# A change to a kernel

A Trainium2 kernel in raw Bass. Each change is traced through the code before it is run; then its result is given, and at the end why.

## The inputs

From the reference program:

~~~python
kernel_name = 'mk_gnn_preln_d2_gnn_r8_4f386d'
_drawn_inputs = setup_inputs
def setup_inputs(seed: int=0):
    np.random.seed(seed)
    _w = jnp.asarray
    def _rec_inputs():
        import jax
        import jax.numpy as jnp
        _gk = jax.random.key(seed)
        x = -0.0005121 + 1.001 * jax.random.normal(jax.random.fold_in(_gk, 1), (12500, 32), jnp.float32)
        src = jax.random.randint(jax.random.fold_in(_gk, 2), (400000,), 0, 12500, jnp.int32)
        dst = jax.random.randint(jax.random.fold_in(_gk, 3), (400000,), 0, 12500, jnp.int32)
        _o = jnp.argsort(dst, stable=True)
        src = src[_o]
        dst = dst[_o]
        edge_attr_32 = -9.77346e-05 + 0.999888 * jax.random.normal(jax.random.fold_in(_gk, 12), (400000, 32), jnp.float32)
        node_vec1 = jax.random.uniform(jax.random.fold_in(_gk, 13), (12500, 1), jnp.float32, 0.0, 0.999991)
        node_vec1_n2 = jax.random.uniform(jax.random.fold_in(_gk, 14), (12500, 1), jnp.float32, 0.0, 0.999991)
        return (x, src, dst, edge_attr_32, node_vec1, node_vec1_n2)
    x, src, dst, edge_attr_32, node_vec1, node_vec1_n2 = _rec_inputs()
    def _L0_gnn_setup():
        import jax, jax.numpy as jnp
        import numpy as np
        N_NODES = 12500
        N_EDGES = 200000
        D_FEAT = 32
        key = jax.random.key(seed)
        k1, k2, k3, k4, k5 = jax.random.split(key, 5)
        src_feats = jax.random.normal(k1, (N_NODES, D_FEAT), dtype=jnp.float32)
        cj = jax.random.uniform(k2, (N_NODES, 1), dtype=jnp.float32)
        ci = jax.random.uniform(k3, (N_NODES, 1), dtype=jnp.float32)
        src_idx = jax.random.randint(k4, (N_EDGES,), 0, N_NODES, dtype=jnp.int32)
        dst_idx = jax.random.randint(k5, (N_EDGES,), 0, N_NODES, dtype=jnp.int32)
        return {'src_feats': src_feats, 'cj': cj, 'ci': ci, 'src_idx': src_idx, 'dst_idx': dst_idx}
    _L0_gnn_all = _L0_gnn_setup()
    _L0_gnn_in = {k: v for k, v in _L0_gnn_all.items() if k in ()}
    del _L0_gnn_all
    def _L1_gnn_setup():
        import jax, jax.numpy as jnp
        import numpy as np
        N_NODES = 6250
        N_EDGES = 200000
        D_FEAT = 32
        key = jax.random.key(seed)
        k1, k2, k3, k4 = jax.random.split(key, 4)
        node_feat = jax.random.normal(k1, (N_NODES, D_FEAT), dtype=jnp.float32)
        edge_feat = jax.random.normal(k2, (N_EDGES, D_FEAT), dtype=jnp.float32)
        eps = jnp.zeros((1,), dtype=jnp.float32)
        src = jax.random.randint(k3, (N_EDGES,), 0, N_NODES, dtype=jnp.int64)
        dst = jax.random.randint(k4, (N_EDGES,), 0, N_NODES, dtype=jnp.int64)
        return {'node_feat': node_feat, 'edge_feat': edge_feat, 'eps': eps, 'src': src, 'dst': dst}
    _L1_gnn_all = _L1_gnn_setup()
    _L1_gnn_in = {k: v for k, v in _L1_gnn_all.items() if k in ('eps',)}
    del _L1_gnn_all
    return {'x': x, 'src': src, 'dst': dst, 'edge_attr_32': edge_attr_32, 'node_vec1': node_vec1, 'node_vec1_n2': node_vec1_n2, 'L1_gnn_eps': _L1_gnn_in['eps']}
def setup_inputs(seed=0):
    import zlib
    import numpy as np
    out = dict(_drawn_inputs(seed))
    spreads = {}
    factors = {}
    for name, (base, spread) in spreads.items():
        noise = np.random.default_rng([zlib.crc32(name.encode()), seed]).standard_normal(out[name].shape)
        drawn = base * np.exp(spread * noise) if base else spread * noise
        out[name] = jnp.asarray(drawn.astype(out[name].dtype))
    for name, factor in factors.items():
        out[name] = (out[name] * factor).astype(out[name].dtype)
    return out
~~~

## The kernel

This version passes the check below. Parts that the changes do not touch are left out, as marked.

~~~python
import concourse.bass as bass
from concourse import mybir
from contextlib import ExitStack
F32 = mybir.dt.float32
I32 = mybir.dt.int32
F16 = mybir.dt.float16
BF16 = mybir.dt.bfloat16
ALU = mybir.AluOpType
ACT = mybir.ActivationFunctionType
AX = mybir.AxisListType.X
LN_EPS = 1e-5
def gnn_two_layers(nc, x, src, dst, edge_attr, node_vec1, node_vec1_n2, eps, out):
    N, F = x.shape
    E = src.shape[0]
    P = 128
    TILES = 25
    PT = [5, 4]
    PTMAX = max(PT)
    GT = [TILES - n for n in PT]
    SUPER = P * TILES
    NS = E // SUPER
    SLOTS = 2
    assert E == NS * SUPER and NS % SLOTS == 1 and 3 < NS <= P
    WINDOW = 128
    NP = 125
    C = N // NP
    CHUNKS = 4
    CC = C // CHUNKS
    assert N == NP * C and C == CHUNKS * CC
    WINDOWS = -(-N // WINDOW)
    ACC = N + WINDOW
    LAYERS = 2
    S = 3
    J = 5
    G = C // J
    GC = CC // J
    assert C == G * J and CC == GC * J
    WIDE = F * S * J
    BATCH = 4
    ACT_BATCHES = 2
    DVE_BATCHES = G // BATCH - ACT_BATCHES
    DVE_GROUPS = DVE_BATCHES * BATCH
    assert G % BATCH == 0
    MIDDLE = G // 2
    ROUND = 1.5 * 2.0 ** 23
    LOADS = [1, 2]
    def done(s):
        return s + SLOTS + 1
    def whole(s):
        return isinstance(s, int) and s in (0, NS - 1)
    def gathers(s, slot, use):
        if slot == 1:
            return 16 * GT[1] * (use + 1)
        return 16 * (TILES + GT[0] * use + (TILES - GT[0] if whole(s) and s > 0 else 0))
    def freed(s):
        return s + 1
    src_v = src.rearrange("(r j) -> r j", j=TILES)
# ... lines 58 to 64 left out
    tables = [nc.dram_tensor(f"table{l}", (N, F), F32, kind="Internal").ap() for l in range(LAYERS)]
    tables_v = [t.rearrange("(p c) f -> p c f", c=C) for t in tables]
    ctx = ExitStack()
    with ctx:
        def sb(name, shape, dt=F32):
            return ctx.enter_context(nc.sbuf_tensor(name, shape, dt))
        def pb(name, shape, dt=F32):
            return ctx.enter_context(nc.psum_tensor(name, shape, dt))
        def sem(name):
            return ctx.enter_context(nc.semaphore(name))
# ... lines 75 to 77 left out
        iota_sb = sb("iota_sb", [P, WINDOW])
        window_start = sb("window_start", [P, WINDOWS])
        group_key = sb("group_key", [NP, G])
        less_group_key = sb("less_group_key", [NP, G])
        one = sb("one", [P, 1])
# ... lines 83 to 95 left out
        parts = sb("parts", [NP, G * WIDE], BF16)
        parts_v = parts[:].rearrange("p (g f s j) -> p g j f s", f=F, s=S, j=J)
        src_key = sb("src_key", [P, NS * PTMAX], F16)
        member = sb("member", [P, NS * PTMAX, J], BF16)
        key = sb("key", [P, NS, TILES])
        dst_all = key[:].bitcast(I32)
        base = sb("base", [P, NS])
# ... lines 103 to 107 left out
        rows = sb("rows", [P, SLOTS, TILES, F])
        attr = sb("attr", [P, SLOTS, TILES, F])
        message_room = sb("message", [P, SLOTS * TILES * F * S], BF16)
        message = message_room[:].rearrange("p (a e s) -> p a e s", a=SLOTS, s=S)
        src_onehot = [sb(f"src_onehot{k}", [NP, G, PT[k] * P], BF16) for k in range(SLOTS)]
        pieces = src_onehot[0][:].rearrange("p g e -> p (g e)").bitcast(F32).rearrange("p (k c f) -> p k c f", c=CC, f=F)
        product = [pieces[:, k, :, :] for k in range(CHUNKS)]
        squares = [pieces[:, CHUNKS + k, :, :] for k in range(CHUNKS)]
        pieces = message_room[0:NP, :].bitcast(F32).rearrange("p (k n) -> p k n", n=CC * F)
        left_over = [pieces[:, k, :].rearrange("p (g j f) -> p g j f", j=J, f=F) for k in range(3)]
        key_copy = sb("key_copy", [NP, PTMAX * P], F16)
        picked = sb("picked", [P, PTMAX * WIDE], BF16)
        dst_onehot = sb("dst_onehot", [P, SLOTS, TILES, WINDOW], BF16)
        room = dst_onehot[:].rearrange("p a b c -> p (a b c)").bitcast(F32)
        EDGES = NS * PTMAX
        row_of, col_of, group_of, scaled = (room[:, k * EDGES:(k + 1) * EDGES] for k in range(4))
# ... lines 124 to 133 left out
        BANK = 512
        candidates = pb("candidates", [P, PTMAX, BANK])
        agg_ps = pb("agg_ps", [P, BANK])
        agg = agg_ps[0:F * S, 0:WINDOW]
        joined = agg_ps[0:F, WINDOW:2 * WINDOW]
        key_banks = [pb(f"key_rows{k}", [P, 2 * BANK], F16) for k in range(SLOTS)]
        key_rows = [key_banks[k][0:NP, 0:PT[k] * P] for k in range(SLOTS)]
        iota = key_banks[1][:, 2 * (BANK - WINDOW):].bitcast(F32)
        low_ps, high_ps = (agg_ps[0:NS, k * P:(k + 1) * P] for k in range(2))
        spread_ps = [agg_ps[:, 2 * P + k * NS:2 * P + (k + 1) * NS] for k in range(2)]
        def nodes_in(k):
            pair = candidates[0:NP, 2 * (k % 2):2 * (k % 2) + 2, :].rearrange("p b n -> p (b n)")
            return pair[:, 0:CC * F].rearrange("p (c f) -> p c f", f=F)
        def per_layer(name):
            return [sem(f"{name}{l}") for l in range(LAYERS)]
        def per_slot(name):
            return [[sem(f"{name}{l}_{k}") for k in range(SLOTS)] for l in range(LAYERS)]
# ... lines 151 to 170 left out
        parts_ready = sem("parts_ready")
# ... lines 172 to 177 left out
        loaded = per_slot("loaded")
        gathered = per_slot("gathered")
        key_rows_ready = per_layer("key_rows_ready")
        src_onehot_ready = per_layer("src_onehot_ready")
        act_onehot_ready = per_layer("act_onehot_ready")
        key_copied = per_layer("key_copied")
        distance_ready = per_layer("distance_ready")
        candidates_ready = per_layer("candidates_ready")
        picked_ready = per_layer("picked_ready")
        rows_ready = per_layer("rows_ready")
        rows_added = sem("rows_added")
        message1_ready = per_layer("message1_ready")
# ... lines 190 to 217 left out
        def chunk(k):
            return slice(k * CC, (k + 1) * CC)
        HELPED = CHUNKS - 1
        def center(eng, k):
            return eng.tensor_tensor(centered[:, chunk(k), :], xs[:, chunk(k), :], per_node(mean, k), ALU.subtract)
        def add_product(eng, k):
            return eng.tensor_tensor(xs[:, chunk(k), :], xs[:, chunk(k), :], product[k], ALU.add)
        def per_node(t, k):
            return t[:, chunk(k)].unsqueeze(2).to_broadcast([NP, CC, F])
        def edge_rows(s):
            return bass.ds(s * P, P)
        def over_supertiles(eng, step):
            step(0, 0, 0, 2)
            with eng.Fori(0, (NS - 3) // 2) as i:
                step(2 * i + 1, 1, i, 2)
                step(2 * i + 2, 0, i + 1, 2)
            step(NS - 2, 1, (NS - 3) // 2, 1)
            step(NS - 1, 0, (NS - 1) // 2, 0)
        def spread_beyond(eng):
            eng.wait_ge(flag_ready, 1)
            return eng.value_load(any_beyond_i[0:1, 0:1], min_val=0, max_val=1)
        def summed(l, slot):
            return (rows if l == 0 else attr)[:, slot, :, :].rearrange("p j f -> p (j f)")
        @block.sync
        def _(sp):
# ... lines 243 to 245 left out
            sp.dma_start(ci[:], ci_v).then_inc(small_loaded, 16)
            sp.dma_start(eps_in[:], eps.partition_broadcast(NP)).then_inc(small_loaded, 16)
            sp.dma_start(src_pe, src_pv[:, :, TILES - PTMAX:TILES]).then_inc(src_pe_loaded, 16)
            def load(l, s, slot, landed):
                sp.dma_start(src_i[:, slot, :], src_v[edge_rows(s), :]).then_inc(landed, 16)
                if l == 1:
                    sp.dma_start(attr[:, slot, :, :].rearrange("p j f -> p (j f)"),
                                 attr_v[edge_rows(s), :]).then_inc(landed, 16)
            for l in range(LAYERS):
                def step(s, slot, use, left):
                    sp.wait_ge(messages_ready[l], freed(s))
                    load(l, s, slot, loaded[l][slot])
                over_supertiles(sp, step)
# ... lines 259 to 265 left out
        def _(pool):
            pool.memset(zero[:], 0.0).then_inc(ln_eps_ready, 1)
            pool.memset(ln_eps[:], LN_EPS).then_inc(ln_eps_ready, 1)
            pool.memset(ident[:], 0.0).then_inc(pool_steps, 1)
# ... lines 270 to 287 left out
            def gather(l, slot, tiles, landed):
                pool.sem_inc(gathers_begun, 1)
                for j in range(tiles):
                    pool.indirect_dma_start(
                        rows[:, slot, j, :], None, tables[l],
                        bass.IndirectOffsetOnAxis(ap=src_i[:, slot, j:j + 1], axis=0),
                    ).then_inc(landed, 16)
            for l in range(LAYERS):
                for k in range(HELPED):
                    if l == 1:
                        pool.wait_ge(product_ready, k + 1)
                        add_product(pool, k).then_inc(x1_ready, 1)
                    pool.wait_ge(mean_ready, l * HELPED + k + 1)
                    center(pool, k).then_inc(centered_ready, 1)
                def step(s, slot, use, left):
                    pool.wait_ge(loaded[l][slot], 16 * LOADS[l] * (use + 1))
                    pool.wait_ge(messages_ready[l], freed(s))
                    pool.wait_ge(table_stored[l], 16 * CHUNKS)
                    gather(l, slot, TILES if whole(s) else GT[slot], gathered[l][slot])
                over_supertiles(pool, step)
                with pool.If(spread_beyond(pool) > 0):
                    with pool.Fori(0, NS) as s:
                        pool.wait_ge(far_loaded[l], 16 * LOADS[l] * (s + 1))
                        gather(l, 0, TILES, far_gathered[l])
        @block.scalar
        def _(act):
            act.wait_ge(ln_eps_ready, 2)
            act.wait_ge(consts_ready, 7)
            def square(l, k):
                if k < HELPED:
                    act.wait_ge(centered_ready, l * HELPED + k + 1)
                else:
                    act.wait_ge(last_centered, l + 1)
                nc.scalar.activation(squares[k], centered[:, chunk(k), :], ACT.Square).then_inc(squares_ready, 1)
            def table_part1(l, k):
                for g in range(k * GC, (k + 1) * GC):
                    last = nc.scalar.activation(parts_v[:, g, :, :, 0], centered[:, g * J:(g + 1) * J, :], ACT.Copy)
                last.then_inc(part1_ready, 1)
            def deviation(l, k):
                act.wait_ge(var_ready, l * CHUNKS + k + 1)
                nc.scalar.activation(std[:, chunk(k)], sumsq[:, chunk(k)], ACT.Sqrt, bias=ln_eps[0:NP, 0:1],
                                     scale=1.0 / F).then_inc(std_ready, 1)
            def first_part(l, slot, ready):
                nc.scalar.activation(message[:, slot, :, 0], summed(l, slot),
                                     ACT.Copy if l == 0 else ACT.Relu).then_inc(ready, 1)
            def second_part(l, slot, ready):
                nc.scalar.activation(message[:, slot, :, 1], summed(l, slot), ACT.Copy).then_inc(ready, 1)
            for l in range(LAYERS):
                def store_table(k):
                    act.wait_ge(table_ready, l * CHUNKS + k + 1)
                    act.dma_start(tables_v[l][:, chunk(k), :], centered[:, chunk(k), :]).then_inc(table_stored[l], 16)
                for i in range(CHUNKS + 3):
                    if 0 <= i - 2 < CHUNKS:
# ... lines 341 to 345 left out
                if l == 0:
                    act.dma_start(dst_all, dst_pv).then_inc(dst_loaded, 16)
                for k in range(CHUNKS):
                    table_part1(l, k)
                def src_onehots(n, slot):
                    act.wait_ge(key_copied[l], n)
                    for b in range(ACT_BATCHES):
                        groups = range(DVE_GROUPS + b * BATCH, DVE_GROUPS + (b + 1) * BATCH)
                        for g in groups:
                            last = nc.scalar.activation(src_onehot[slot][:, g, :], key_copy[:, 0:PT[slot] * P], ACT.Abs,
                                                        bias=less_group_key[:, g:g + 1])
                        last.then_inc(distance_ready[l], 1)
                        act.wait_ge(distance_ready[l], (n - 1) * ACT_BATCHES + b + 1)
                        for g in groups:
                            last = nc.scalar.activation(src_onehot[slot][:, g, :], src_onehot[slot][:, g, :], ACT.Relu,
                                                        bias=one[0:NP, 0:1], scale=-1.0)
                        last.then_inc(act_onehot_ready[l], 1)
                if l == 1:
                    act.wait_ge(nodes_ready, CHUNKS)
                def copy_window(s):
                    act.wait_ge(agg_ready[l], s + 1)
                    nc.scalar.activation(window_sums[:], agg, ACT.Copy).then_inc(agg_copied[l], 1)
                nc.scalar.activation(acc[:], zero[0:F, 0:1].to_broadcast([F, ACC]), ACT.Copy).then_inc(acc_zeroed, 1)
                def step(s, slot, use, left):
                    if left == 2:
                        if not whole(s):
                            act.wait_ge(messages_ready[l], done(s - 1))
                        src_onehots(s + 1, 1 - slot)
                    if not (isinstance(s, int) and s == 0):
                        copy_window(s - 1)
                    if isinstance(s, int) and s == 0:
                        act.wait_ge(parts_ready, (l + 1) * CHUNKS)
                    if l == 0:
                        act.wait_ge(gathered[l][slot], gathers(s, slot, use))
                        if not whole(s):
                            act.wait_ge(rows_ready[l], s)
                    else:
                        act.wait_ge(rows_added, s + 1)
                    first_part(l, slot, message1_ready[l])
                    act.wait_ge(message1_left[l], s + 1)
                    second_part(l, slot, message2_ready[l])
                over_supertiles(act, step)
# ... lines 388 to 402 left out
        def _(pe):
            def search_windows():
                pe.wait_ge(ends_ready, 2)
                for k, turned in enumerate((low_ps, high_ps)):
                    nc.tensor.transpose(turned, ends[:, k, :], ident[:]).then_inc(ends_turned, 1)
                pe.wait_ge(spread_ready, 2)
                for k in range(2):
                    nc.tensor.matmul(spread_ps[k], spread[:, k, :], ident[0:NS, 0:NS], start=True,
                                     stop=True).then_inc(base_spread, 1)
            def products(slot, finished):
                for j in range(TILES):
                    last = nc.tensor.matmul(agg, message[:, slot, j * F:(j + 1) * F, :].rearrange("p f s -> p (f s)"),
                                            dst_onehot[:, slot, j, :], start=(j == 0), stop=(j == TILES - 1))
                last.then_inc(finished, 1)
            for l in range(LAYERS):
                def keys(s, slot):
                    for t in range(PT[slot]):
                        column = src_key[:, bass.ds(s * PTMAX + PTMAX - PT[slot] + t, 1)].to_broadcast([P, NP])
                        last = nc.tensor.transpose(key_rows[slot][:, t * P:(t + 1) * P], column, ident16[:])
                    last.then_inc(key_rows_ready[l], 1)
                def join_window(s):
                    pe.wait_ge(agg_copied[l], s + 1)
                    nc.tensor.matmul(joined, join[:], window_sums[:], start=True, stop=True).then_inc(joined_ready[l], 1)
                def candidate_rows(n, slot, between=None):
                    for g in range(G):
                        if isinstance(n, int) and n == 1 and g % GC == 0:
                            pe.wait_ge(parts_ready, l * CHUNKS + g // GC + 1)
                        if g % BATCH == 0 and g < DVE_GROUPS:
                            pe.wait_ge(src_onehot_ready[l], (n - 1) * DVE_BATCHES + g // BATCH + 1)
                        elif g % BATCH == 0:
                            pe.wait_ge(act_onehot_ready[l], (n - 1) * ACT_BATCHES + g // BATCH - DVE_BATCHES + 1)
                        for t in range(PT[slot]):
                            last = nc.tensor.matmul(candidates[:, t, 0:WIDE], src_onehot[slot][:, g, t * P:(t + 1) * P],
                                                    parts[:, g * WIDE:(g + 1) * WIDE], start=(g == 0), stop=(g == G - 1))
                        if between is not None and g == BATCH - 1:
                            join_window(between)
                    last.then_inc(candidates_ready[l], 1)
                pe.wait_ge(src_key_ready, 2)
                if l == 1:
                    pe.wait_ge(product_ready, CHUNKS)
                keys(1, 1)
                def step(s, slot, use, left):
                    first = isinstance(s, int) and s == 0
                    if left == 2:
                        keys(s + 2, slot)
                        if not first:
                            pe.wait_ge(picked_ready[l], s)
                        candidate_rows(s + 1, 1 - slot, None if first else s - 1)
                    else:
                        join_window(s - 1)
                    if first and l == 0:
                        search_windows()
                    pe.wait_ge(messages_ready[l], done(s))
                    products(slot, agg_ready[l])
                over_supertiles(pe, step)
                join_window(NS - 1)
                with pe.If(spread_beyond(pe) > 0):
                    with pe.Fori(0, NS) as s:
                        with pe.Fori(0, WINDOWS) as w:
                            pe.wait_ge(far_messages[l], s + 1)
                            pe.wait_ge(far_onehot[l], s * WINDOWS + w + 1)
                            pe.wait_ge(far_added[l], s * WINDOWS + w + 1)
# ... lines 465 to 477 left out
        def _(dve):
            steps = [0]
            def link(ins):
                steps[0] += 1
                ins.then_inc(dve_steps, 1)
                dve.wait_ge(dve_steps, steps[0])
# ... lines 484 to 491 left out
            def sum_squares(l, k):
                dve.wait_ge(squares_ready, l * CHUNKS + k + 1)
                nc.vector.reduce_sum(sumsq[:, chunk(k)], squares[k], AX).then_inc(var_ready, 1)
            def table_rows(l, k):
                dve.wait_ge(std_ready, l * CHUNKS + k + 1)
                link(nc.vector.reciprocal(rstd[:, chunk(k)], std[:, chunk(k)]))
                if l == 0:
                    link(nc.vector.tensor_tensor(rstd[:, chunk(k)], rstd[:, chunk(k)], cj[:, chunk(k)], ALU.mult))
                nc.vector.scalar_tensor_tensor(centered[:, chunk(k), :], centered[:, chunk(k), :], 0.0,
                                               per_node(rstd, k), ALU.max, ALU.mult).then_inc(table_ready, 1)
# ... lines 502 to 527 left out
            dve.wait_ge(src_pe_loaded, 16)
            src_flat = src_pe.rearrange("p s t -> p (s t)")
            link(nc.vector.tensor_scalar(scaled, src_flat, 1.0 / C, 0.5 / C - 0.5, ALU.mult, ALU.add))
            link(nc.vector.tensor_scalar(row_of, scaled, ROUND, ROUND, ALU.add, ALU.subtract))
            link(nc.vector.scalar_tensor_tensor(col_of, row_of, -float(C), src_flat, ALU.mult, ALU.add))
            link(nc.vector.tensor_scalar(scaled, col_of, 1.0 / J, 0.5 / J - 0.5, ALU.mult, ALU.add))
            link(nc.vector.tensor_scalar(group_of, scaled, ROUND, ROUND, ALU.add, ALU.subtract))
            link(nc.vector.scalar_tensor_tensor(col_of, group_of, -float(J), col_of, ALU.mult, ALU.add))
            link(nc.vector.tensor_scalar(group_of, group_of, float(P), -float(MIDDLE * P), ALU.mult, ALU.add))
            nc.vector.tensor_tensor(src_key[:], group_of, row_of, ALU.add).then_inc(src_key_ready, 1)
            def search_windows():
                dve.wait_ge(dst_loaded, 16)
                nc.vector.tensor_reduce(ends[:, 0, :], dst_all, AX, ALU.min).then_inc(ends_ready, 1)
                nc.vector.tensor_reduce(ends[:, 1, :], dst_all, AX, ALU.max).then_inc(ends_ready, 1)
                link(nc.vector.tensor_tensor(
                    member[:], iota_sb[:, 0:J].unsqueeze(1).to_broadcast([P, EDGES, J]),
                    col_of.unsqueeze(2).to_broadcast([P, EDGES, J]), ALU.is_equal))
                dve.wait_ge(ends_turned, 2)
                link(nc.vector.tensor_reduce(ends_of[:, 0:1], low_ps, AX, ALU.min))
                link(nc.vector.tensor_reduce(ends_of[:, 1:2], high_ps, AX, ALU.max))
                link(nc.vector.tensor_tensor(span, ends_of[:, 1:2], ends_of[:, 0:1], ALU.subtract))
                link(nc.vector.tensor_scalar(beyond, span, float(WINDOW), None, ALU.is_ge))
                nc.vector.tensor_copy(spread[:, 0, :], ends_of[:, 0:1].to_broadcast([NS, P])).then_inc(spread_ready, 1)
                nc.vector.tensor_copy(spread[:, 1, :], beyond.to_broadcast([NS, P])).then_inc(spread_ready, 1)
            def place_windows():
                dve.wait_ge(base_spread, 2)
                link(nc.vector.tensor_copy(base[:], spread_ps[0]))
                link(nc.vector.tensor_copy(base_i[:], spread_ps[0]))
                link(nc.vector.reduce_max(any_beyond[:], spread_ps[1], AX))
                nc.vector.tensor_copy(any_beyond_i[:], any_beyond[:]).then_inc(flag_ready, 1)
                link(nc.vector.tensor_scalar(base1[:], base[:], 1.0, None, ALU.add))
            def window_keys(some):
                n = len(range(NS)[some])
                link(nc.vector.tensor_tensor(key[:, some, :], dst_all[:, some, :],
                                             base[:, some].unsqueeze(2).to_broadcast([P, n, TILES]), ALU.subtract))
            for l in range(LAYERS):
                def src_onehots(n, slot):
                    dve.wait_ge(key_rows_ready[l], n)
                    if not isinstance(n, int):
                        dve.wait_ge(distance_ready[l], (n - 1) * ACT_BATCHES)
                    nc.vector.tensor_copy(key_copy[:, 0:PT[slot] * P], key_rows[slot]).then_inc(key_copied[l], 1)
                    for g in range(DVE_GROUPS):
                        one = nc.vector.tensor_scalar(src_onehot[slot][:, g, :], key_rows[slot], group_key[:, g:g + 1],
                                                      None, ALU.is_equal)
                        if g % BATCH == BATCH - 1:
                            one.then_inc(src_onehot_ready[l], 1)
                def dst_onehots(slot, keys):
                    return nc.vector.tensor_tensor(
                        dst_onehot[:, slot, :, :], iota.unsqueeze(1).to_broadcast([P, TILES, WINDOW]),
                        keys.unsqueeze(2).to_broadcast([P, TILES, WINDOW]), ALU.is_equal)
                def add_rows(slot, added):
                    nc.vector.tensor_tensor(attr[:, slot, :, :], attr[:, slot, :, :], rows[:, slot, :, :],
                                            ALU.add).then_inc(added, 1)
                def after_first_part(slot, ready):
                    if l == 0:
                        nc.vector.tensor_tensor(summed(l, slot), summed(l, slot), message[:, slot, :, 0],
                                                ALU.subtract).then_inc(ready, 1)
                    else:
                        nc.vector.scalar_tensor_tensor(summed(l, slot), summed(l, slot), 0.0, message[:, slot, :, 0],
                                                       ALU.max, ALU.subtract).then_inc(ready, 1)
                def third_part(slot, ready):
                    nc.vector.tensor_tensor(message[:, slot, :, 2], summed(l, slot), message[:, slot, :, 1],
                                            ALU.subtract).then_inc(ready, 1)
                def add_window(s):
                    first = dve.value_load(base_i[0:1, bass.ds(s, 1)], min_val=0, max_val=N - 1)
                    dve.wait_ge(joined_ready[l], s + 1)
                    dve.wait_ge(acc_added[l], s + 1)
                    window = acc[:, bass.ds(first, WINDOW)]
                    nc.vector.tensor_tensor(window, window, joined, ALU.add).then_inc(acc_added[l], 1)
                table_parts(l, 0)
                src_onehots(1, 1)
# ... lines 599 to 603 left out
                    window_keys(slice(0, 1))
                dve.wait_ge(acc_zeroed, l + 1)
                dve.sem_inc(acc_added[l], 1)
                def step(s, slot, use, left):
                    first = isinstance(s, int) and s == 0
                    if left == 2 and not first:
                        src_onehots(s + 1, 1 - slot)
                    def edge_windows():
                        if slot == 1 and left == 2:
                            dve.wait_ge(key_rows_ready[l], s + 2)
                        dst_onehots(slot, key[:, bass.ds(s, 1), :].rearrange("p o j -> p (o j)"))
                    if whole(s):
                        edge_windows()
                    else:
                        dve.wait_ge(candidates_ready[l], s)
                        n = PT[slot]
                        nc.vector.tensor_tensor(
                            picked[:, 0:n * WIDE].rearrange("p (t q j) -> p t q j", t=n, j=J),
                            candidates[:, 0:n, 0:WIDE].rearrange("p t (q j) -> p t q j", j=J),
                            member[:, bass.ds(s * PTMAX + PTMAX - n, n), :].unsqueeze(2).to_broadcast([P, n, F * S, J]),
                            ALU.mult).then_inc(picked_ready[l], 1)
                        dve.wait_ge(picked_ready[l], s)
                        nc.vector.reduce_sum(rows[:, slot, GT[slot]:TILES, :],
                                             picked[:, 0:n * WIDE].rearrange("p (t f k) -> p t f k", t=n, f=F),
                                             AX).then_inc(rows_ready[l], 1)
                    if l == 1:
                        if not whole(s):
                            dve.wait_ge(rows_ready[l], s)
                        dve.wait_ge(gathered[l][slot], gathers(s, slot, use))
                        dve.wait_ge(loaded[l][slot], 16 * LOADS[l] * (use + 1))
                        add_rows(slot, rows_added)
                    if not whole(s):
                        edge_windows()
                    dve.wait_ge(message1_ready[l], s + 1)
                    after_first_part(slot, message1_left[l])
                    if not first:
                        add_window(s - 1)
                    dve.wait_ge(message2_ready[l], s + 1)
                    third_part(slot, messages_ready[l])
                    if first and l == 0:
                        window_keys(slice(1, NS))
                    elif first:
                        link(nc.vector.scalar_tensor_tensor(xs[:], centered[:], eps1[:, 0:1], xs[:], ALU.mult, ALU.add))
# ... lines 647 to 681 left out
                def read_nodes(k):
                    dve.wait_ge(nodes_ready, l * CHUNKS + k + 1)
# ... lines 684 to 707 left out
_INS = ['x', 'src', 'dst', 'edge_attr_32', 'node_vec1', 'node_vec1_n2', 'L1_gnn_eps']
def kernel(**inputs):
# ... lines 710 to 714 left out
    for name in _INS:
        a = np.ascontiguousarray(inputs[name])
        arrays[f"in_{name}"] = a
        args.append(nc.dram_tensor(f"in_{name}", a.shape, mybir.dt.from_np(a.dtype), kind="ExternalInput").ap())
    out = nc.dram_tensor("out", inputs['x'].shape, F32, kind="ExternalOutput").ap()
# ... lines 720 to 723 left out
~~~

## The check

Each version is built for the chip and then run in the instruction-level simulator with its race detector on. The run must end, and the outputs must be finite and agree with the reference within bounds. A version can fail by a data race, a semaphore race, a deadlock, NaN or inf, wrong values, a read of memory that it has not written, or a refusal by the build. The simulator fills memory that was never written with NaN and refuses most reads of bytes that still belong to an earlier tile.

## Change 1, to the kernel above

~~~diff
--- before.py
+++ after.py
@@ -14,13 +14,15 @@
     E = src.shape[0]
     P = 128
     TILES = 25
-    PT = [5, 4]
+    PT = [5, 5, 5, 4]
+    ROUND = len(PT)
     PTMAX = max(PT)
+    EARLY = 3
     GT = [TILES - n for n in PT]
     SUPER = P * TILES
     NS = E // SUPER
     SLOTS = 2
-    assert E == NS * SUPER and NS % SLOTS == 1 and 3 < NS <= P
+    assert E == NS * SUPER and NS % ROUND == 1 and ROUND == 2 * SLOTS and ROUND < NS <= P
     WINDOW = 128
     NP = 125
     C = N // NP
@@ -42,16 +44,19 @@
     DVE_GROUPS = DVE_BATCHES * BATCH
     assert G % BATCH == 0
     MIDDLE = G // 2
-    ROUND = 1.5 * 2.0 ** 23
+    TO_INTEGER = 1.5 * 2.0 ** 23
     LOADS = [1, 2]
     def done(s):
         return s + SLOTS + 1
     def whole(s):
         return isinstance(s, int) and s in (0, NS - 1)
-    def gathers(s, slot, use):
-        if slot == 1:
-            return 16 * GT[1] * (use + 1)
-        return 16 * (TILES + GT[0] * use + (TILES - GT[0] if whole(s) and s > 0 else 0))
+    def uses(phase, r):
+        return 2 * r + phase // SLOTS
+    def gathers(s, phase, r):
+        slot = phase % SLOTS
+        count = GT[slot] if phase < SLOTS else GT[slot] + GT[slot + SLOTS]
+        wholes = (slot == 0) + (whole(s) and s > 0)
+        return 16 * (r * (GT[slot] + GT[slot + SLOTS]) + count + wholes * (TILES - GT[0]))
     def freed(s):
         return s + 1
     src_v = src.rearrange("(r j) -> r j", j=TILES)
@@ -96,7 +101,8 @@
         parts = sb("parts", [NP, G * WIDE], BF16)
         parts_v = parts[:].rearrange("p (g f s j) -> p g j f s", f=F, s=S, j=J)
         src_key = sb("src_key", [P, NS * PTMAX], F16)
-        member = sb("member", [P, NS * PTMAX, J], BF16)
+        member_of = sb("member_of", [P, NS * PTMAX], F16)
+        member = sb("member", [P, PTMAX, J], BF16)
         key = sb("key", [P, NS, TILES])
         dst_all = key[:].bitcast(I32)
         base = sb("base", [P, NS])
@@ -109,7 +115,7 @@
         attr = sb("attr", [P, SLOTS, TILES, F])
         message_room = sb("message", [P, SLOTS * TILES * F * S], BF16)
         message = message_room[:].rearrange("p (a e s) -> p a e s", a=SLOTS, s=S)
-        src_onehot = [sb(f"src_onehot{k}", [NP, G, PT[k] * P], BF16) for k in range(SLOTS)]
+        src_onehot = [sb(f"src_onehot{k}", [NP, G, PTMAX * P], BF16) for k in range(SLOTS)]
         pieces = src_onehot[0][:].rearrange("p g e -> p (g e)").bitcast(F32).rearrange("p (k c f) -> p k c f", c=CC, f=F)
         product = [pieces[:, k, :, :] for k in range(CHUNKS)]
         squares = [pieces[:, CHUNKS + k, :, :] for k in range(CHUNKS)]
@@ -137,7 +143,7 @@
         agg = agg_ps[0:F * S, 0:WINDOW]
         joined = agg_ps[0:F, WINDOW:2 * WINDOW]
         key_banks = [pb(f"key_rows{k}", [P, 2 * BANK], F16) for k in range(SLOTS)]
-        key_rows = [key_banks[k][0:NP, 0:PT[k] * P] for k in range(SLOTS)]
+        key_rows = [key_banks[k][0:NP, 0:PTMAX * P] for k in range(SLOTS)]
         iota = key_banks[1][:, 2 * (BANK - WINDOW):].bitcast(F32)
         low_ps, high_ps = (agg_ps[0:NS, k * P:(k + 1) * P] for k in range(2))
         spread_ps = [agg_ps[:, 2 * P + k * NS:2 * P + (k + 1) * NS] for k in range(2)]
@@ -182,8 +188,11 @@
         act_onehot_ready = per_layer("act_onehot_ready")
         key_copied = per_layer("key_copied")
         distance_ready = per_layer("distance_ready")
-        candidates_ready = per_layer("candidates_ready")
-        picked_ready = per_layer("picked_ready")
+        early_candidates = per_layer("early_candidates")
+        late_candidates = per_layer("late_candidates")
+        member_ready = per_layer("member_ready")
+        early_picked = per_layer("early_picked")
+        late_picked = per_layer("late_picked")
         rows_ready = per_layer("rows_ready")
         rows_added = sem("rows_added")
         message1_ready = per_layer("message1_ready")
@@ -227,12 +236,13 @@
         def edge_rows(s):
             return bass.ds(s * P, P)
         def over_supertiles(eng, step):
-            step(0, 0, 0, 2)
-            with eng.Fori(0, (NS - 3) // 2) as i:
-                step(2 * i + 1, 1, i, 2)
-                step(2 * i + 2, 0, i + 1, 2)
-            step(NS - 2, 1, (NS - 3) // 2, 1)
-            step(NS - 1, 0, (NS - 1) // 2, 0)
+            step(0, 0, 0, ROUND)
+            with eng.Fori(0, (NS - ROUND) // ROUND) as r:
+                for phase in range(1, ROUND):
+                    step(r * ROUND + phase, phase, r, ROUND)
+                step((r + 1) * ROUND, 0, r + 1, ROUND)
+            for s in range(NS - ROUND, NS):
+                step(s, s % ROUND, s // ROUND, NS - 1 - s)
         def spread_beyond(eng):
             eng.wait_ge(flag_ready, 1)
             return eng.value_load(any_beyond_i[0:1, 0:1], min_val=0, max_val=1)
@@ -252,7 +262,8 @@
                     sp.dma_start(attr[:, slot, :, :].rearrange("p j f -> p (j f)"),
                                  attr_v[edge_rows(s), :]).then_inc(landed, 16)
             for l in range(LAYERS):
-                def step(s, slot, use, left):
+                def step(s, phase, r, left):
+                    slot = phase % SLOTS
                     sp.wait_ge(messages_ready[l], freed(s))
                     load(l, s, slot, loaded[l][slot])
                 over_supertiles(sp, step)
@@ -299,11 +310,12 @@
                         add_product(pool, k).then_inc(x1_ready, 1)
                     pool.wait_ge(mean_ready, l * HELPED + k + 1)
                     center(pool, k).then_inc(centered_ready, 1)
-                def step(s, slot, use, left):
-                    pool.wait_ge(loaded[l][slot], 16 * LOADS[l] * (use + 1))
+                def step(s, phase, r, left):
+                    slot = phase % SLOTS
+                    pool.wait_ge(loaded[l][slot], 16 * LOADS[l] * (uses(phase, r) + 1))
                     pool.wait_ge(messages_ready[l], freed(s))
                     pool.wait_ge(table_stored[l], 16 * CHUNKS)
-                    gather(l, slot, TILES if whole(s) else GT[slot], gathered[l][slot])
+                    gather(l, slot, TILES if whole(s) else GT[phase], gathered[l][slot])
                 over_supertiles(pool, step)
                 with pool.If(spread_beyond(pool) > 0):
                     with pool.Fori(0, NS) as s:
@@ -347,17 +359,18 @@
                     act.dma_start(dst_all, dst_pv).then_inc(dst_loaded, 16)
                 for k in range(CHUNKS):
                     table_part1(l, k)
-                def src_onehots(n, slot):
+                def src_onehots(n, phase):
+                    slot, edges = phase % SLOTS, PT[phase] * P
                     act.wait_ge(key_copied[l], n)
                     for b in range(ACT_BATCHES):
                         groups = range(DVE_GROUPS + b * BATCH, DVE_GROUPS + (b + 1) * BATCH)
                         for g in groups:
-                            last = nc.scalar.activation(src_onehot[slot][:, g, :], key_copy[:, 0:PT[slot] * P], ACT.Abs,
+                            last = nc.scalar.activation(src_onehot[slot][:, g, 0:edges], key_copy[:, 0:edges], ACT.Abs,
                                                         bias=less_group_key[:, g:g + 1])
                         last.then_inc(distance_ready[l], 1)
                         act.wait_ge(distance_ready[l], (n - 1) * ACT_BATCHES + b + 1)
                         for g in groups:
-                            last = nc.scalar.activation(src_onehot[slot][:, g, :], src_onehot[slot][:, g, :], ACT.Relu,
+                            last = nc.scalar.activation(src_onehot[slot][:, g, 0:edges], src_onehot[slot][:, g, 0:edges], ACT.Relu,
                                                         bias=one[0:NP, 0:1], scale=-1.0)
                         last.then_inc(act_onehot_ready[l], 1)
                 if l == 1:
@@ -366,17 +379,18 @@
                     act.wait_ge(agg_ready[l], s + 1)
                     nc.scalar.activation(window_sums[:], agg, ACT.Copy).then_inc(agg_copied[l], 1)
                 nc.scalar.activation(acc[:], zero[0:F, 0:1].to_broadcast([F, ACC]), ACT.Copy).then_inc(acc_zeroed, 1)
-                def step(s, slot, use, left):
-                    if left == 2:
+                def step(s, phase, r, left):
+                    slot = phase % SLOTS
+                    if left >= 2:
                         if not whole(s):
                             act.wait_ge(messages_ready[l], done(s - 1))
-                        src_onehots(s + 1, 1 - slot)
+                        src_onehots(s + 1, (phase + 1) % ROUND)
                     if not (isinstance(s, int) and s == 0):
                         copy_window(s - 1)
                     if isinstance(s, int) and s == 0:
                         act.wait_ge(parts_ready, (l + 1) * CHUNKS)
                     if l == 0:
-                        act.wait_ge(gathered[l][slot], gathers(s, slot, use))
+                        act.wait_ge(gathered[l][slot], gathers(s, phase, r))
                         if not whole(s):
                             act.wait_ge(rows_ready[l], s)
                     else:
@@ -415,39 +429,48 @@
                                             dst_onehot[:, slot, j, :], start=(j == 0), stop=(j == TILES - 1))
                 last.then_inc(finished, 1)
             for l in range(LAYERS):
-                def keys(s, slot):
-                    for t in range(PT[slot]):
-                        column = src_key[:, bass.ds(s * PTMAX + PTMAX - PT[slot] + t, 1)].to_broadcast([P, NP])
+                def keys(n, phase):
+                    slot = phase % SLOTS
+                    for t in range(PT[phase]):
+                        column = src_key[:, bass.ds(n * PTMAX + PTMAX - PT[phase] + t, 1)].to_broadcast([P, NP])
                         last = nc.tensor.transpose(key_rows[slot][:, t * P:(t + 1) * P], column, ident16[:])
                     last.then_inc(key_rows_ready[l], 1)
                 def join_window(s):
                     pe.wait_ge(agg_copied[l], s + 1)
                     nc.tensor.matmul(joined, join[:], window_sums[:], start=True, stop=True).then_inc(joined_ready[l], 1)
-                def candidate_rows(n, slot, between=None):
-                    for g in range(G):
-                        if isinstance(n, int) and n == 1 and g % GC == 0:
-                            pe.wait_ge(parts_ready, l * CHUNKS + g // GC + 1)
-                        if g % BATCH == 0 and g < DVE_GROUPS:
-                            pe.wait_ge(src_onehot_ready[l], (n - 1) * DVE_BATCHES + g // BATCH + 1)
-                        elif g % BATCH == 0:
-                            pe.wait_ge(act_onehot_ready[l], (n - 1) * ACT_BATCHES + g // BATCH - DVE_BATCHES + 1)
-                        for t in range(PT[slot]):
-                            last = nc.tensor.matmul(candidates[:, t, 0:WIDE], src_onehot[slot][:, g, t * P:(t + 1) * P],
+                def candidate_rows(n, phase, joins, more):
+                    for t in range(PT[phase]):
+                        if joins and t == 0:
+                            pe.wait_ge(early_picked[l], n - 1)
+                        if joins and t == EARLY:
+                            pe.wait_ge(late_picked[l], n - 1)
+                        for g in range(G):
+                            if not joins and t == 0 and g % GC == 0:
+                                pe.wait_ge(parts_ready, l * CHUNKS + g // GC + 1)
+                            if t == 0 and g % BATCH == 0 and g < DVE_GROUPS:
+                                pe.wait_ge(src_onehot_ready[l], (n - 1) * DVE_BATCHES + g // BATCH + 1)
+                            elif t == 0 and g % BATCH == 0:
+                                pe.wait_ge(act_onehot_ready[l], (n - 1) * ACT_BATCHES + g // BATCH - DVE_BATCHES + 1)
+                            last = nc.tensor.matmul(candidates[:, t, 0:WIDE],
+                                                    src_onehot[phase % SLOTS][:, g, t * P:(t + 1) * P],
                                                     parts[:, g * WIDE:(g + 1) * WIDE], start=(g == 0), stop=(g == G - 1))
-                        if between is not None and g == BATCH - 1:
-                            join_window(between)
-                    last.then_inc(candidates_ready[l], 1)
+                        if t == EARLY - 1:
+                            last.then_inc(early_candidates[l], 1)
+                        if t == 0 and joins:
+                            join_window(n - 2)
+                        if t == 0 and more:
+                            keys(n + 2, (phase + 2) % ROUND)
+                    last.then_inc(late_candidates[l], 1)
                 pe.wait_ge(src_key_ready, 2)
                 if l == 1:
                     pe.wait_ge(product_ready, CHUNKS)
                 keys(1, 1)
-                def step(s, slot, use, left):
+                keys(2, 2)
+                def step(s, phase, r, left):
+                    slot = phase % SLOTS
                     first = isinstance(s, int) and s == 0
-                    if left == 2:
-                        keys(s + 2, slot)
-                        if not first:
-                            pe.wait_ge(picked_ready[l], s)
-                        candidate_rows(s + 1, 1 - slot, None if first else s - 1)
+                    if left >= 2:
+                        candidate_rows(s + 1, (phase + 1) % ROUND, not first, left == ROUND)
                     else:
                         join_window(s - 1)
                     if first and l == 0:
@@ -528,20 +551,17 @@
             dve.wait_ge(src_pe_loaded, 16)
             src_flat = src_pe.rearrange("p s t -> p (s t)")
             link(nc.vector.tensor_scalar(scaled, src_flat, 1.0 / C, 0.5 / C - 0.5, ALU.mult, ALU.add))
-            link(nc.vector.tensor_scalar(row_of, scaled, ROUND, ROUND, ALU.add, ALU.subtract))
+            link(nc.vector.tensor_scalar(row_of, scaled, TO_INTEGER, TO_INTEGER, ALU.add, ALU.subtract))
             link(nc.vector.scalar_tensor_tensor(col_of, row_of, -float(C), src_flat, ALU.mult, ALU.add))
             link(nc.vector.tensor_scalar(scaled, col_of, 1.0 / J, 0.5 / J - 0.5, ALU.mult, ALU.add))
-            link(nc.vector.tensor_scalar(group_of, scaled, ROUND, ROUND, ALU.add, ALU.subtract))
-            link(nc.vector.scalar_tensor_tensor(col_of, group_of, -float(J), col_of, ALU.mult, ALU.add))
+            link(nc.vector.tensor_scalar(group_of, scaled, TO_INTEGER, TO_INTEGER, ALU.add, ALU.subtract))
+            link(nc.vector.scalar_tensor_tensor(member_of[:], group_of, -float(J), col_of, ALU.mult, ALU.add))
             link(nc.vector.tensor_scalar(group_of, group_of, float(P), -float(MIDDLE * P), ALU.mult, ALU.add))
             nc.vector.tensor_tensor(src_key[:], group_of, row_of, ALU.add).then_inc(src_key_ready, 1)
             def search_windows():
                 dve.wait_ge(dst_loaded, 16)
                 nc.vector.tensor_reduce(ends[:, 0, :], dst_all, AX, ALU.min).then_inc(ends_ready, 1)
                 nc.vector.tensor_reduce(ends[:, 1, :], dst_all, AX, ALU.max).then_inc(ends_ready, 1)
-                link(nc.vector.tensor_tensor(
-                    member[:], iota_sb[:, 0:J].unsqueeze(1).to_broadcast([P, EDGES, J]),
-                    col_of.unsqueeze(2).to_broadcast([P, EDGES, J]), ALU.is_equal))
                 dve.wait_ge(ends_turned, 2)
                 link(nc.vector.tensor_reduce(ends_of[:, 0:1], low_ps, AX, ALU.min))
                 link(nc.vector.tensor_reduce(ends_of[:, 1:2], high_ps, AX, ALU.max))
@@ -561,14 +581,15 @@
                 link(nc.vector.tensor_tensor(key[:, some, :], dst_all[:, some, :],
                                              base[:, some].unsqueeze(2).to_broadcast([P, n, TILES]), ALU.subtract))
             for l in range(LAYERS):
-                def src_onehots(n, slot):
+                def src_onehots(n, phase):
+                    slot, edges = phase % SLOTS, PT[phase] * P
                     dve.wait_ge(key_rows_ready[l], n)
                     if not isinstance(n, int):
                         dve.wait_ge(distance_ready[l], (n - 1) * ACT_BATCHES)
-                    nc.vector.tensor_copy(key_copy[:, 0:PT[slot] * P], key_rows[slot]).then_inc(key_copied[l], 1)
+                    nc.vector.tensor_copy(key_copy[:, 0:edges], key_rows[slot][:, 0:edges]).then_inc(key_copied[l], 1)
                     for g in range(DVE_GROUPS):
-                        one = nc.vector.tensor_scalar(src_onehot[slot][:, g, :], key_rows[slot], group_key[:, g:g + 1],
-                                                      None, ALU.is_equal)
+                        one = nc.vector.tensor_scalar(src_onehot[slot][:, g, 0:edges], key_rows[slot][:, 0:edges],
+                                                      group_key[:, g:g + 1], None, ALU.is_equal)
                         if g % BATCH == BATCH - 1:
                             one.then_inc(src_onehot_ready[l], 1)
                 def dst_onehots(slot, keys):
@@ -604,36 +625,44 @@
                     window_keys(slice(0, 1))
                 dve.wait_ge(acc_zeroed, l + 1)
                 dve.sem_inc(acc_added[l], 1)
-                def step(s, slot, use, left):
+                def step(s, phase, r, left):
+                    slot = phase % SLOTS
                     first = isinstance(s, int) and s == 0
-                    if left == 2 and not first:
-                        src_onehots(s + 1, 1 - slot)
-                    def edge_windows():
-                        if slot == 1 and left == 2:
-                            dve.wait_ge(key_rows_ready[l], s + 2)
-                        dst_onehots(slot, key[:, bass.ds(s, 1), :].rearrange("p o j -> p (o j)"))
-                    if whole(s):
-                        edge_windows()
-                    else:
-                        dve.wait_ge(candidates_ready[l], s)
-                        n = PT[slot]
+                    if left >= 2 and not first:
+                        src_onehots(s + 1, (phase + 1) % ROUND)
+                    if first:
+                        dve.wait_ge(key_rows_ready[l], 3)
+                    elif slot == 1 and left > 2:
+                        dve.wait_ge(key_rows_ready[l], s + 2)
+                    dst_onehots(slot, key[:, bass.ds(s, 1), :].rearrange("p o j -> p (o j)"))
+                    if not whole(s):
+                        n = PT[phase]
+                        def pick(first, end):
+                            tiles = slice(first, end)
+                            return nc.vector.tensor_tensor(
+                                picked[:, first * WIDE:end * WIDE].rearrange("p (t q j) -> p t q j", t=end - first, j=J),
+                                candidates[:, tiles, 0:WIDE].rearrange("p t (q j) -> p t q j", j=J),
+                                member[:, tiles, :].unsqueeze(2).to_broadcast([P, end - first, F * S, J]), ALU.mult)
                         nc.vector.tensor_tensor(
-                            picked[:, 0:n * WIDE].rearrange("p (t q j) -> p t q j", t=n, j=J),
-                            candidates[:, 0:n, 0:WIDE].rearrange("p t (q j) -> p t q j", j=J),
-                            member[:, bass.ds(s * PTMAX + PTMAX - n, n), :].unsqueeze(2).to_broadcast([P, n, F * S, J]),
-                            ALU.mult).then_inc(picked_ready[l], 1)
-                        dve.wait_ge(picked_ready[l], s)
-                        nc.vector.reduce_sum(rows[:, slot, GT[slot]:TILES, :],
+                            member[:, 0:n, :], iota_sb[:, 0:J].unsqueeze(1).to_broadcast([P, n, J]),
+                            member_of[:, bass.ds(s * PTMAX + PTMAX - n, n)].unsqueeze(2).to_broadcast([P, n, J]),
+                            ALU.is_equal).then_inc(member_ready[l], 1)
+                        dve.wait_ge(member_ready[l], s)
+                        dve.wait_ge(early_candidates[l], s)
+                        pick(0, EARLY).then_inc(early_picked[l], 1)
+                        dve.wait_ge(late_candidates[l], s)
+                        pick(EARLY, n).then_inc(late_picked[l], 1)
+                        dve.wait_ge(early_picked[l], s)
+                        dve.wait_ge(late_picked[l], s)
+                        nc.vector.reduce_sum(rows[:, slot, GT[phase]:TILES, :],
                                              picked[:, 0:n * WIDE].rearrange("p (t f k) -> p t f k", t=n, f=F),
                                              AX).then_inc(rows_ready[l], 1)
                     if l == 1:
                         if not whole(s):
                             dve.wait_ge(rows_ready[l], s)
-                        dve.wait_ge(gathered[l][slot], gathers(s, slot, use))
-                        dve.wait_ge(loaded[l][slot], 16 * LOADS[l] * (use + 1))
+                        dve.wait_ge(gathered[l][slot], gathers(s, phase, r))
+                        dve.wait_ge(loaded[l][slot], 16 * LOADS[l] * (uses(phase, r) + 1))
                         add_rows(slot, rows_added)
-                    if not whole(s):
-                        edge_windows()
                     dve.wait_ge(message1_ready[l], s + 1)
                     after_first_part(slot, message1_left[l])
                     if not first:
~~~

### Trace

1. The hunks in order.
- Constants: `PT = [5, 5, 5, 4]`, `ROUND = 4`, `EARLY = 3`. The rounding constant becomes `TO_INTEGER`.
- `uses` and `gathers` take a phase and a round.
- `member` shrinks to [P, 5, 5], and `member_of` [P, 625] F16 is new.
- `src_onehot` and `key_rows` are sized by `PTMAX` in both slots.
- Semaphores: `candidates_ready` and `picked_ready` become early/late pairs, and `member_ready` is new.
- `over_supertiles` unrolls by four with a static tail of four.
- SP, Pool and ACT steps use phases.
- PE: `candidate_rows` goes tile by tile; `join_window` and `keys(n + 2)` come after tile 0; `keys(2, 2)` is issued up front.
- DVE setup writes `member_of`. The DVE step moves `dst_onehots` ahead of the candidate wait and splits the pick.

2. Trips. NS = 400000/3200 = 125 and 125 % 4 = 1. The loop count is 121//4 = 30, so r = 0..29 gives s = 1..120. The tail is s = 121, 122, 123, 124 with phases 1, 2, 3, 0, r = 30, 30, 30, 31 and left = 3, 2, 1, 0. Every s runs once with phase s % 4.

3. Gather counts. GT = [20, 20, 20, 21].
- Slot 0: s=0 expects 20+5 = 25, s=2 expects 40+5 = 45, s=4 expects 40+20+5 = 65. Pool issues 25, 20, 20.
- s=124 expects 31*40+20+10 = 1270. Pool issues 25 + 61*20 + 25 = 1270.
- Slot 1: s=1 expects 20, s=3 expects 41, s=5 expects 61. Pool issues 20, 21, 20.
- `uses` gives 0, 0, 1, 1, 2 for s = 0..4, which matches the loads per slot. The counts agree.

4. Sizes. G = 20, so slot 1 of `src_onehot` grows from 20*512*2 = 20480 to 25600 bytes. `member` falls from 6250 to 50 and `member_of` adds 1250. The net is +170 bytes per partition. Some tensors are declared in omitted lines, so no total can be formed, and the growth is small. `key_rows[1]` ends at fp16 column 640 and `iota` begins at 768, so they do not overlap. Six more semaphores are created: ten new against four removed.

5. Does PE write the key bank that holds `iota` while DVE reads it? The Trainium skill's PSUM page makes that an error even at different columns. Odd keys go to that bank. PE step s issues `keys(s+3)`, so even s writes it.
- s=0: DVE waits `key_rows_ready[l] >= 3`, so keys 1, 2 and 3 are finished.
- Even s > 0: PE first waits `early_picked[l] >= n - 1 = s`. DVE raises that after `dst_onehots` of step s in its FIFO, so the read is finished.
- Odd s: DVE waits `key_rows_ready >= s + 2`. Those keys come from PE step s-1. The next odd write is in step s+1, behind `early_picked >= s+1`.
- s=121: left = 3, it waits for 123, and step 120 issued `keys(123)`. s=123: left = 1 and no keys remain.
No overlap.

6. Are the old key rows still being read when overwritten? Tile 0 of `candidate_rows(n)` waits `src_onehot_ready` up to 3n, which is every DVE group of n, before `keys(n + 2)` touches that slot. ACT reads only `key_copy`. For `keys(2, 2)` no earlier rows of that layer exist in bank 0, and layer 1 waits `product_ready` first. Keys issued are 1..123, exactly those that `src_onehots` asks for.

7. `src_onehots` on DVE skips its wait when n is an int. Formerly that was n = 1 only; now steps 121 and 122 pass n = 122 and 123. Can DVE overwrite `key_copy` while ACT still runs Abs for n-1? For n = 122, Abs(121) is in ACT step 120. ACT then waits `distance_ready` for both batches, and only later issues `first_part(120)` raising `message1_ready` to 121. DVE waited `message1_ready >= 121` in step 120, before step 121. The same chain through step 121 covers n = 123. The skipped wait is covered.

8. `dst_onehots(s)` now precedes the candidates wait, which used to prove `products(s-2)` finished. What proves it now? For slot 1, `keys(s+2)` sits in PE step s-1 behind those products. For slot 0, `key_rows_ready >= s+1` is met by PE step s-2, before `products(s-2)`, so it proves nothing. However, DVE step s-1 ran `add_window(s-2)`, which waits `joined_ready >= s-1`. That join waits `agg_copied`, and ACT copied after `agg_ready` rose on the last matmul of `products(s-2)`. For s = 2 this is `add_window(0)` in step 1. Ordered.

9. Candidate banks. Tiles 0..2 of n wait `early_picked >= n-1`, and tiles 3 and up wait `late_picked >= n-1`. `early_candidates` rises on tile 2, g = 19; `late_candidates` rises on the final tile (4, or 3 in phase 3). These are different instructions. DVE reads banks 0..2 while PE writes 3 and 4, which are different banks. Each bank's group now runs start to stop contiguously. `keys` keeps its own local `last`. Step 1 waits for 1 and the pick of step 1 supplies it; the last, n = 123, waits for 122.

10. Reuse of `src_onehot`: DVE writes n+2 in step n+1, after waiting `late_candidates >= n` in step n. ACT waits `messages_ready >= done(n) = n+3`, raised by `third_part(n)` later still. Safe for late tiles too.

11. `member_of` values are 0..4, exact in F16, in a buffer of its own, so the later writes to `room` do not destroy them. Every column is written in setup under `link`. `member` is written then waited with `member_ready >= s`; steps 1..123 supply s. The previous pick was waited through `late_picked`. `picked` is waited in both halves, and the previous `reduce_sum` is proven done by `rows_ready` (DVE in layer 1, via ACT and `message1_ready` in layer 0). Operands are SBUF beside at most one PSUM tensor, with partition start 0. Phase 3 gives `pick(3, 4)`, one tile, and offset 5s+1 matches source tiles 21..24. The parameter `first` inside `pick` leaves the outer `first` alone.

12. Column 20 of `rows` slot 1 alternates between DVE (phase 1) and gather (phase 3). The gather waits `messages_ready >= s+1`, after both readers and the writer of s-2. The opposite direction is covered by `gathered`, waited by ACT or DVE before the messages of s-2.

13. Is there a cycle? DVE step 0 waits for `keys(3)`, which needs PE tile 0 of n=1: all parts, 3 DVE batches, 2 ACT batches. The printed producers come before DVE step 0 or in ACT's opening of step 0; `table_parts` is partly omitted. PE's `search_windows` follows without needing DVE step 0. In step s, `join_window(s-1)` needs ACT `copy_window(s-1)`, which needs `agg_ready = s` from PE step s-1. DVE's late wait for s is served by PE step s-1, which needs `late_picked = s-1`. Each edge points back. Joins cover 0..121 inside candidates, 122 and 123 in the else branch, and 124 at the end.

14. Agg bank: `products(s)` waits `messages_ready >= s+3`, raised by `third_part(s)` after `add_window(s-1)` read `joined`. The join itself waits for ACT's copy. No two engines meet there.

15. The riskiest new access is the earlier `dst_onehots` write in slot 0, closed by `dve.wait_ge(joined_ready[l], s + 1)` in the previous step. The dropped `distance_ready` wait is closed by `message1_ready`. What stays open is register use in longer bodies and the omitted lines. The forecast is a pass.

Verdict before the run: it passes the check (chance of passing: 86 in 100).

### Result

The version passed the check.

## Why change 1 passed

A near version failed with a data race:

~~~text
PsumBankConflict: PSUM bank conflict (core 0): PE WRITE(key_rows1) and the earlier DVE READ(key_rows1) both use PSUM bank 7, partitions 0-31, and nothing orders them: the earlier instruction is DVE instruction #2706 and engine PE is only synchronized with DVE instructions through #2705.
Prior Instruction I-6028 : DVE TensorTensor out=[dt.bfloat16@dst_onehot_set:[[6400, 128], [1, 3200]]] in=[dt.float32@key_rows1_set+384:[[512, 128], [0, 25], [1, 128]], dt.float32@key_set:[[3125, 128], [1, 25], [0, 128]]] op=AluOpType.is_equal 
[cut]
~~~

From that version to this one:

~~~diff
--- before.py
+++ after.py
@@ -631,5 +631,7 @@
                     if left >= 2 and not first:
                         src_onehots(s + 1, (phase + 1) % ROUND)
-                    if slot == 1 and left > 2:
+                    if first:
+                        dve.wait_ge(key_rows_ready[l], 3)
+                    elif slot == 1 and left > 2:
                         dve.wait_ge(key_rows_ready[l], s + 2)
                     dst_onehots(slot, key[:, bass.ds(s, 1), :].rearrange("p o j -> p (o j)"))
~~~

The weakest place is PSUM bank 7, which holds both `key_rows1` and `iota`. In step 0 the call `keys(n + 2, (phase + 2) % ROUND)` now writes keys 3 there, after tile 0 of `candidate_rows(1, ...)`. For even s > 0, PE first passes `pe.wait_ge(early_picked[l], n - 1)`, which follows DVE's read of `iota`. In step 0 `joins` is false, so that gate is absent.

What remains in layer 1 is `dve.wait_ge(key_rows_ready[l], 3)`: keys 1, 2 and 3 are complete before `dst_onehots` reads `iota`, and the next write to this bank, keys 5 in step 2, waits for `early_picked` 2.

The near version lacks the `if first:` wait. Its message names a PE write of `key_rows1` and a DVE `is_equal` reading `key_rows1_set+384`. The `dst_onehot_set` and `key_set` operands have no offset, which fits slot 0 and s = 0. PE was synchronised only one DVE instruction short of that read.

Before the change PE wrote keys 3 in step 1, after `pe.wait_ge(messages_ready[l], done(s))` of step 0, so the read was already over. The rule comes from the PSUM page and the message: two engines must not meet in one bank and quadrant, even at different columns.

On a chip. No chip run of this version is shown, and a pass in the simulator leaves that open.

The trace in hindsight. The forecast was right. Step 5 decided it: it takes s = 0 by itself and closes it with the wait for 3, the very line the near version lacks. Step 8 is too wide in "For slot 1, `keys(s+2)` sits in PE step s-1": at s = 123 no keys 125 exist and `left` is 1, so DVE makes no such wait. The `joined_ready` chain given next for slot 0 also covers that step. Step 13 leans on the partly left-out `table_parts`. Step 4 formed no space total; the pass settles that the buffers fit and that the ten new semaphores against four removed are accepted. It also settles the doubt about registers in the longer loop bodies.

To carry over. When a PE write into a PSUM bank that also holds a constant read by DVE is issued earlier, check the first trip separately: the wait that guards later trips may be conditional and absent there.
